# A change to a kernel

A Trainium2 kernel in raw Bass for eight cores. Each change is traced through the code before it is run; then its result is given, and at the end why.

## The inputs

From the reference program:

~~~python
kernel_name = 'mk_recurrent_d1_jaxref_1024_5a69b7'
def setup_inputs(seed: int = 0):
    np.random.seed(seed)
    _w = jnp.asarray
    def _L0_attn_setup():
        import jax, jax.numpy as jnp
        import numpy as np
        N_EMBD = 1024
        N_HEAD = 16
        HEAD_DIM = N_EMBD // N_HEAD
        LATENT_DIM = N_EMBD // 2
        B, T = (4, 2048)
        key = jax.random.key(seed)
        ks = jax.random.split(key, 5)
        def init(k, fan_in, fan_out):
            bound = 1.0 / np.sqrt(fan_in)
            return jax.random.uniform(k, (fan_in, fan_out), jnp.float32, -bound, bound)
        return {'x': jax.random.normal(ks[0], (B, T, N_EMBD), jnp.float32), 'Wc_down': init(ks[1], N_EMBD, LATENT_DIM), 'Wq_up': init(ks[2], LATENT_DIM, N_EMBD), 'Wkv_up': init(ks[3], LATENT_DIM, 2 * HEAD_DIM), 'Wc_proj': init(ks[4], N_EMBD, N_EMBD)}
    _L0_attn_in = _L0_attn_setup()
    def _L0_ffn_setup():
        import jax, jax.numpy as jnp
        import numpy as np
        DIM = 1024
        HIDDEN = 3072
        SCALE = 1.0 / 127.0
        def _dequant(w_int, dtype):
            return w_int.astype(dtype) * jnp.asarray(SCALE, dtype)
        key = jax.random.key(seed)
        k_x, k_g, k_u, k_d = jax.random.split(key, 4)
        x = jax.random.normal(k_x, (4, 2048, DIM), dtype=jnp.float32)
        w_gate = jax.random.randint(k_g, (HIDDEN, DIM), -127, 128, dtype=jnp.int32)
        w_up = jax.random.randint(k_u, (HIDDEN, DIM), -127, 128, dtype=jnp.int32)
        w_down = jax.random.randint(k_d, (DIM, HIDDEN), -127, 128, dtype=jnp.int32)
        return {'x': x, 'w_gate': w_gate, 'w_up': w_up, 'w_down': w_down}
    _L0_ffn_in = _L0_ffn_setup()
    _d = {
        "L0_attn_x": _L0_attn_in["x"],
        "L0_attn_Wc_down": _L0_attn_in["Wc_down"],
        "L0_attn_Wq_up": _L0_attn_in["Wq_up"],
        "L0_attn_Wkv_up": _L0_attn_in["Wkv_up"],
        "L0_attn_Wc_proj": _L0_attn_in["Wc_proj"],
        "L0_ffn_w_gate": _L0_ffn_in["w_gate"],
        "L0_ffn_w_up": _L0_ffn_in["w_up"],
        "L0_ffn_w_down": _L0_ffn_in["w_down"],
    }
    _x0 = _d["L0_attn_x"]
    _d["L0_attn_x"] = jax.random.normal(jax.random.fold_in(jax.random.key(seed), 1), (2, 8192, 1024), dtype=_x0.dtype)
    del _x0
    return _d
~~~

## The kernel

This version passes the check below. Parts that the changes do not touch are left out, as marked.

~~~python
from collections import deque
from contextlib import ExitStack
import numpy as np
import ml_dtypes
import concourse.bass as bass
import concourse.mybir as mybir
from concourse.bass_utils import run_bass_kernel_spmd
F32 = mybir.dt.float32
BF16 = mybir.dt.bfloat16
I32 = mybir.dt.int32
AF = mybir.ActivationFunctionType
ALU = mybir.AluOpType
# ... lines 13 to 16 left out
T = 8192
D = 1024
NH = 16
HD = 64
LAT = 512
FH = 3072
NG = T // 512
DK = D // 128
LK = LAT // 128
FM = FH // 128
# ... lines 27 to 29 left out
NBLK = NG // 4
XR = 4
WR = 3
DR = 9
PR = 7
NPASS = 4
LB = NG - 4
# ... lines 37 to 45 stand in the diff
    def __init__(self, sem, n, t):
        self.sem = sem
        self.n = n
        self.t = t
def x_place(j):
# ... lines 51 to 53 left out
class Plan:
    RATE = {"sync": 250.0, "gpsimd": 170.0}
    LATE = {"tensor": 150.0, "vector": 110.0, "scalar": 200.0, "gpsimd": 150.0, "sync": 0.0}
    def __init__(self):
        self.order = {k: [] for k in ("tensor", "vector", "scalar", "gpsimd", "sync")}
        self.count = {}
        self.at = {}
        self.freed = {}
        self.bank = {}
        self.buf = {}
# ... lines 64 to 70 stand in the diff
        t = self.T[engine]
        for ev in after:
# ... lines 73 to 80 stand in the diff
            t = self.expect(engine, c + (self.LATE[engine] if i else 0.0), after)
        if step is not None:
            self.order[engine].append(step)
        ev = None
        if sem is not None:
            n = self.count[sem] = self.count.get(sem, 0) + by
            ev = Event(sem, n, t + self.LATE[engine])
            self.at[name or step] = ev
        return ev
    def load(self, engine, step, kb, sem, after=()):
# ... lines 91 to 93 left out
        n = self.count[sem] = self.count.get(sem, 0) + 16
        ev = self.at[step] = Event(sem, n, self.dma_t[engine] + 4500.0)
        return ev
def make_plan():
    p = Plan()
    def now():
        return p.T["tensor"]
    def ready(*evs):
        t = 0.0
        for k in evs:
            if k is None:
# ... lines 105 to 111 stand in the diff
    h_free = []
    wd_free = [None] * DR
    x_tok = {}
    x_free = {}
# ... lines 116 to 127 left out
    t_mk = p.load("sync", ("mask",), 64, "mask")
# ... lines 129 to 131 left out
    t_cst = p.step("gpsimd", ("const",), 2100.0, sem="const")
    p.step("scalar", ("table",), 1300.0)
    free_banks = {4: [], 5: [], 7: []}
    def bank_t():
        if not free_banks:
            return INF
        return min(ready(*f) for f in free_banks.values())
    def take(job):
        b = min(free_banks, key=lambda k: ready(*free_banks[k]))
        fr = free_banks.pop(b)
        p.bank[job] = b
        p.freed[job] = fr
        return b, fr
    def give(b, evs):
        free_banks[b] = evs
    teff_tok = []
    def gen_teff():
# ... lines 149 to 157 left out
        for hf in range(2):
# ... lines 159 to 161 left out
            eng, c = ("scalar", 400.0) if hf == 0 else ("vector", 430.0)
# ... lines 163 to 209 left out
    k_tok = {}
    v_tok = {}
    kmx_tok = {}
    q_tok = {}
    bias_tok = {}
# ... lines 215 to 217 left out
    qT_free = [None, None]
    bnd_free = [None, None]
    q_done = set()
    slot_done = set()
    def gen_group(g):
        evs = []
        for jj in range(4):
# ... lines 225 to 234 left out
        yield lambda: 0.0 if g < 4 or g - 2 in q_done else INF
        par = g % 2
        oc = p.step("gpsimd", ("own", g), 1300.0, evs + (own_free[par] if g >= 4 else []), "own")
        own_tok[g] = oc
        if g >= 4:
# ... lines 240 to 253 stand in the diff
        xnT_free[0] = [mm, oc]
        yield lambda: max(ready(ksq), bank_t())
        b, fr = take(("ksum", g))
        mm = pe(("ksum", g), mm_cost(512), [ksq, t_cst] + fr, f"fill{b}")
# ... lines 258 to 264 left out
        b, fr = take(("lat", e))
# ... lines 266 to 276 left out
        for half in range(2):
# ... lines 278 to 287 left out
        q_tok[e] = qe
        sq = p.step("gpsimd", ("sq", e), 2200.0, [qe, sq_free[0]], "sq")
        red = None
        for half in range(2):
# ... lines 292 to 298 left out
        b, fr = take(("turn", e))
# ... lines 300 to 307 left out
        bias_tok[e] = a
        bnd_free[par] = a
    gu_tok = {}
    gu_free = [None] * WR
    wd_tok = {}
# ... lines 313 to 327 left out
    def load_wd(n):
        if n < 24 * NBLK:
            c, s = n % 24, n % DR
            p.before["wd", n] = [wd_free[s], wdb_tok[c] if n >= 24 else None, wd_wb[s]]
            wd_tok[n] = p.load("gpsimd" if n < 24 else "sync", ("wd", n), 512 if n < 24 else 256,
                               f"{'fd' if n < 24 else 'sd'}{s}", p.before["wd", n])
            wd_wb[s] = None
    def keep_wd(n):
        if n < 24:
            s = n % DR
            wdb_tok[n] = wd_wb[s] = p.load("sync", ("wd_out", n), 256, f"wb{s}", [wd_tok[n]])
    own_f_tok = {0: None}
# ... lines 340 to 343 left out
    acc_free = [None] * 4
    acc_open = [False] * 4
# ... lines 346 to 350 left out
    si_free = [None, None]
    fetched = set()
    ends = deque()
    held = [False, False]
# ... lines 355 to 360 stand in the diff
                               [own_spill[4 * b + tt], own_f_free[0]]) for tt in range(4)]
    def own_ready(b):
        if b == 0:
            return ready(*[own_tok.get(g) for g in range(4)])
        if b not in own_f_tok:
            if all(4 * b + tt in own_spill for tt in range(4)):
                load_own(b)
# ... lines 368 to 415 stand in the diff
            gu_free[s] = mm
            load_gu(n + WR)
            if n >= FM - DR and n < FM:
                load_wd(n - FM + DR)
        own_f_free[0] = mm
# ... lines 421 to 465 stand in the diff
            fetch(4 * b + tt, nh)
        steps = [(i, tt) for i in range(8) for tt in range(4)] + [(i, tt) for tt in range(4) for i in range(8, 12)]
        for i, tt in steps:
            n = n0 + i
# ... lines 470 to 474 left out
            bd, fr = bs[tt]
            job = ("sum", b, nh, tt)
            p.before[job] = (h_tok[0], None)
            sem = f"fill{bd}" if i == 11 else "wd_used" if tt == 3 else None
            mm = pe(job + (i,), 2 * mm_cost(512), ([wd_tok[n]] if tt == 0 else []) + ([h_tok[0]] + fr if i == 0 else []),
                    sem, name=job if i == 11 else ("wd_used", n))
# ... lines 481 to 490 left out
    def four_t():
        ts = sorted(ready(*f) for f in free_banks.values())
        return ts[3] if len(ts) > 3 else INF
    def fetch(e, nh):
        q = e % 2
        if e < LB and (e, nh) in s_spill and (e, nh) not in fetched and not held[q]:
            held[q] = True
            fetched.add((e, nh))
            p.before["s_in", e, nh] = si_free[q]
            si_tok[q] = p.load("sync", ("s_in", e, nh), 128, f"si{q}", [s_spill[(e, nh)], si_free[q]])
            p.before["xo", e, nh] = xo_free[q]
            xo_tok[q] = p.load("sync", ("xo", e, nh), 256, f"xo{q}", [xo_free[q]])
    def end_ready(e, nh, tt, half):
        if half == 0 and acc_open[tt]:
            return INF
        if half == 1:
            fetch(e, nh)
            if e < LB and (e, nh) not in fetched or LB <= e < NG - 2 and (e, nh) not in s_spill:
                return INF
        return 0.0
    def down_end(e, nh, tt, acc, bd=None):
# ... lines 512 to 538 left out
        acc_free[tt] = u1
# ... lines 540 to 542 left out
        if direct:
            p.before["u2", e, nh] = t_part
            u2 = p.step("vector", ("u2", e, nh), 690.0, [u1, t_part], "u2")
            over = nu == NU
            last = over and e >= LB and nh == 1
# ... lines 548 to 558 left out
        acc_open[tt] = False
        if tt < 2:
            fetch(e + 2, nh)
    units = p.units
    for e in range(NG):
        for hg in range(NPASS):
            order = [("full", t) for t in range(0, 4 * e, 2)] + [("dA", 4 * e), ("dB", 4 * e + 2)]
            if e == NG - 1 and hg == NPASS - 1:
                order = order[-2:] + order[:-2]
            for i, (kind, t) in enumerate(order):
                units.append((e, hg, kind, t, i == 0, i == len(order) - 1))
    NU = len(units)
# ... lines 571 to 579 left out
    p_tok = {}
    bufs = deque([(0, [t_cst]), (1, [t_cst])])
    av_free = [None]
    def p_prior(u):
        w = p.before["slot", u]
        return (True, None) if w is None else (w in av_tok, av_tok.get(w))
    def unit_t(u):
        e, hg, kind, t, first, last = units[u]
# ... lines 588 to 619 stand in the diff
            return INF
        return max(ready(p_tok.get(u), v_tok.get(t // 4)), ready(*av_free) if first and u else 0.0)
    def emit_av(u):
        e, hg, kind, t, first, last = units[u]
        mm = pe(("av", u), 8 * 30.0, [p_tok[u], v_tok[t // 4]] + (av_free if first else []), "av")
        av_tok[u] = mm
        if last:
            emit_norm(e, hg, mm)
# ... lines 628 to 641 left out
        b, fr = take(("yT", e, r))
        mm = pe(("yT", e, r), 4 * 56.0, [yt, t_id] + fr, f"fill{b}")
        y_free[r] = mm
        epi_done.add((e, r))
        ev = p.step("vector", ("yT", e, r), 430.0, [mm, yT_free[par]], f"read{b}", name=("yT_sb", e, r))
# ... lines 647 to 654 left out
        mm = None
        for nh in range(2):
# ... lines 657 to 687 left out
        def step(self):
            try:
                self.at = next(self.gen)
            except StopIteration:
                self.done = True
# ... lines 693 to 698 left out
    def ffn():
        for b in range(NBLK):
            yield from gen_gu(b)
            for nh in range(2):
                yield from (gen_down_alone(b, nh) if nu == NU else gen_down(b, nh))
    urgent = deque()
    background = deque()
# ... lines 706 to 712 stand in the diff
        yield lambda: ready(x_tok.get(12))
        load_gu(1)
        load_gu(2)
        t_wp[0] = p.load("gpsimd", ("wproj",), 4096, "wproj")
        yield lambda: ready(xn_tok.get(T // 128 - 1))
# ... lines 718 to 720 left out
    work = [Work(queries()), Work(gen_teff()), Work(groups())]
    lazy = Work(ffn())
    bg = [Work(ln_all()), Work(later())]
    def pump():
# ... lines 725 to 727 left out
        while moved:
            moved = False
            for w in list(bg):
                if w.done:
                    bg.remove(w)
                elif p.T["vector"] <= now() + (400.0 if len(xn_tok) >= 4 * PRO else 3000.0) and w.at() <= now() + 400.0:
# ... lines 734 to 812 stand in the diff
    def __init__(self, eng):
        self.eng = eng
        self.met = {}
    def wait_ge(self, sem, n):
        if self.met.get(id(sem), 0) < n:
            self.met[id(sem)] = n
            self.eng.wait_ge(sem, n)
def build_program():
# ... lines 821 to 827 left out
    wgu_d = nc.dram_tensor("wgu", [FM, 128, 2 * D], I32, kind="ExternalInput")
    wd_d = nc.dram_tensor("wd", [24, 128, 1024], I32, kind="ExternalInput")
# ... lines 830 to 843 left out
    teffk = sbuf("teffk", [128, DK, 128], BF16)
    teffv = sbuf("teffv", [128, DK, HD], BF16)
# ... lines 846 to 853 left out
    xnT = sbuf("xnT", [128, DK, 512], BF16)
    own_st = sbuf("own_st", [128, 2, DK, 128], BF16)
    own_f = sbuf("own_f", [128, 4, DK, 128], BF16)
# ... lines 857 to 865 left out
    h_sb = sbuf("h_sb", [128, FM, 512], BF16)
    wgu = sbuf("wgu_sb", [128, WR, 2, DK, 128], BF16)
    wdr = sbuf("wdr", [128, DR, 2, 512], BF16)
# ... lines 869 to 892 left out
    ps = es.enter_context(nc.psum_tensor("ps", [128, 4096], F32))
    def bank(b):
        return ps[:, b * 512:(b + 1) * 512]
# ... lines 896 to 903 left out
    units = p.units
    S = {name: es.enter_context(nc.semaphore(name)) for name in p.count}
    ident = ident_sb[:, 0:128]
    def point(ev):
        return S[ev.sem], ev.n
    def at(*step):
        return point(p.at[step])
# ... lines 911 to 915 left out
    def tensor_program(eng):
        pe = Queue(eng)
        def free(job):
            for ev in p.freed[job]:
                pe.wait_ge(*point(ev))
        for step in p.order["tensor"]:
            kind = step[0]
            if kind == "score":
                u = step[1]
                e, hg, unit, t, first, last = units[u]
                par, sb = e % 2, p.buf[u]
# ... lines 927 to 938 left out
                mm.then_inc(S["score"])
            elif kind == "av":
                u = step[1]
                e, hg, unit, t, first, last = units[u]
# ... lines 943 to 945 left out
                if first and u:
                    pe.wait_ge(*(at("y", e, hg - 1) if hg else at("y", e - 1, NPASS - 1)))
                for i in range(8):
                    tt, o, m = i // 4, i // 2 % 2, i % 2
                    c = AVB * 512 + (2 * m + o) * 65
                    blk = (o * 2 + tt) * 2 + m
# ... lines 952 to 957 stand in the diff
                if k2 == 0:
                    if kind == "gate":
                        pe.wait_ge(*at("gu", n))
                        for tt in range(4):
                            blk = n // FM
                            pe.wait_ge(*(at("own_in", 4 * blk + tt) if blk else at("own", tt)))
                    free((kind, n))
                for k in (2 * k2, 2 * k2 + 1):
# ... lines 966 to 988 stand in the diff
                n = (blk * 2 + nh) * 12 + i
                b = p.bank[job]
                if tt == 0:
                    pe.wait_ge(*at("wd", n))
                if i == 0:
                    pe.wait_ge(*at("h", blk * FM + FM - 1))
# ... lines 995 to 999 left out
                if i == 11:
                    mm.then_inc(S[f"fill{b}"])
                elif tt == 3:
                    mm.then_inc(S["wd_used"])
            elif kind == "xT":
                j = step[1]
                b = p.bank[step]
                pe.wait_ge(*at("xn", j))
                pe.wait_ge(*at("ident"))
                free(step)
                for c in range(DK):
# ... lines 1011 to 1034 stand in the diff
                pe.wait_ge(*at("const"))
                free(step)
                mm = eng.matmul(bank(b), ones_sb[:, :], ksq_sb[:, :], start=True, stop=True)
                mm.then_inc(S[f"fill{b}"])
            elif kind == "lat":
                e, m = step[1:]
                b = p.bank["lat", e]
                if m == 0:
                    pe.wait_ge(*at("own", e))
# ... lines 1044 to 1048 left out
                if m == LK - 1:
                    mm.then_inc(S[f"fill{b}"])
            elif kind == "q":
                e, half, m2 = step[1:]
# ... lines 1053 to 1062 left out
                if m2 == 1:
                    mm.then_inc(S[f"fill{b}"])
            elif kind == "qsum":
                e, half = step[1:]
# ... lines 1067 to 1072 left out
                mm.then_inc(S[f"fill{b}"])
# ... lines 1074 to 1142 left out
        for step in p.order["scalar"]:
# ... lines 1144 to 1214 left out
        for step in p.order["vector"]:
# ... lines 1216 to 1256 left out
                v.tensor_copy(kT[:, g * 512:(g + 1) * 512], bank(p.bank["K", g])).then_inc(S[f"read{p.bank['K', g]}"])
# ... lines 1258 to 1332 left out
                v.tensor_tensor(pv, pv, mk, ALU.mult).then_inc(S["cut_v"])
# ... lines 1334 to 1394 left out
                v.scalar_tensor_tensor(gv, t_sb[:, :], 1.0, gv, ALU.add, ALU.mult).then_inc(S["h1"])
# ... lines 1396 to 1445 left out
    def gpsimd_program(g_eng):
# ... lines 1447 to 1449 left out
        for step in p.order["gpsimd"]:
# ... lines 1451 to 1536 left out
                g_eng.tensor_tensor(pv, pv, mk, ALU.mult).then_inc(S["cut_g"])
# ... lines 1538 to 1551 left out
            elif kind == "wd":
# ... lines 1553 to 1556 left out
                g_eng.dma_start(wdr[:, n % DR, :, :].rearrange("p a c -> p (a c)"),
                                wd_d[n, :, :]).then_inc(S[f"fd{n % DR}"], 16)
            elif kind == "out":
                e, nh, sem = step[1:]
                pool.wait_ge(*at("res", e, nh))
                g_eng.dma_start(out_d[e * 128:(e + 1) * 128, half_row(nh)], acc_sb[:, e % 4, :]).then_inc(S[sem], 16)
# ... lines 1563 to 1576 left out
    def sync_program(s_eng):
        sp = Queue(s_eng)
        for step in p.order["sync"]:
            kind = step[0]
            if kind == "x":
                j = step[1]
                if p.before["x", j] is not None:
                    sp.wait_ge(*point(p.before["x", j]))
                s_eng.dma_start(x_tile(j), xb_d[j * 128:(j + 1) * 128, :]).then_inc(S[f"x{x_place(j)}"], 16)
            elif kind == "xo_last":
                q = step[1]
                sp.wait_ge(*point(p.before["xo_last", q]))
# ... lines 1589 to 1595 left out
            elif kind == "own_out":
                g = step[1]
                sp.wait_ge(*at("own", g))
                s_eng.dma_start(own_d[g, :, :],
                                own_tile(g).rearrange("p k n -> p (k n)")).then_inc(S[f"os{g % 2}"], 16)
# ... lines 1601 to 1607 stand in the diff
                n = step[1]
                for ev in p.before["gu", n]:
                    if ev is not None:
                        sp.wait_ge(*point(ev))
                s_eng.dma_start(wgu[:, n % WR, :, :, :].rearrange("p a k c -> p (a k c)"),
                                wgub_d[n % FM, :, :]).then_inc(S[f"sg{n % WR}"], 16)
            elif kind == "gu_out":
                n = step[1]
                sp.wait_ge(*at("gu", n))
                s_eng.dma_start(wgub_d[n, :, :],
                                wgu[:, n % WR, :, :, :].rearrange("p a k c -> p (a k c)")).then_inc(S[f"gub{n % WR}"], 16)
            elif kind == "wd":
                n = step[1]
                for ev in p.before["wd", n]:
                    if ev is not None:
                        sp.wait_ge(*point(ev))
                s_eng.dma_start(wdr[:, n % DR, :, :].rearrange("p a c -> p (a c)"),
                                wdb_d[n % 24, :, :]).then_inc(S[f"sd{n % DR}"], 16)
            elif kind == "wd_out":
                n = step[1]
                sp.wait_ge(*at("wd", n))
                s_eng.dma_start(wdb_d[n, :, :],
                                wdr[:, n % DR, :, :].rearrange("p a c -> p (a c)")).then_inc(S[f"wb{n % DR}"], 16)
            elif kind == "s_out":
                e, nh = step[1:]
                sp.wait_ge(*at("s", e, nh))
                s_eng.dma_start(s_d[e, :, half_row(nh)], s_st[:, nh, :]).then_inc(S[f"sp{nh}"], 16)
            elif kind == "s_in":
                e, nh = step[1:]
                sp.wait_ge(*at("s_out", e, nh))
                if p.before[step] is not None:
                    sp.wait_ge(*point(p.before[step]))
                s_eng.dma_start(s_in[:, e % 2, :], s_d[e, :, half_row(nh)]).then_inc(S[f"si{e % 2}"], 16)
            elif kind == "xo":
                e, nh = step[1:]
                if p.before[step] is not None:
                    sp.wait_ge(*point(p.before[step]))
                s_eng.dma_start(xo_t[:, e % 2, :], xo_d[e * 128:(e + 1) * 128, half_row(nh)]).then_inc(S[f"xo{e % 2}"], 16)
            elif kind == "out":
                e, nh, sem = step[1:]
                sp.wait_ge(*at("res", e, nh))
                s_eng.dma_start(out_d[e * 128:(e + 1) * 128, half_row(nh)], acc_sb[:, e % 4, :]).then_inc(S[sem], 16)
# ... lines 1650 to 1656 left out
    for u, (e, hg, unit, t, first, last) in enumerate(units):
# ... lines 1658 to 1674 left out
    key = (4 * np.arange(32)[None, :] + np.asarray(cls)[:, None]).reshape(128, 1)
    qry = (4 * np.arange(32) + i)[None, :]
    m32 = (key <= qry).astype(np.float32)
    one = np.concatenate([m32, np.ones((128, 32), np.float32)], axis=1)
    two = np.concatenate([np.zeros((128, 32), np.float32), m32], axis=1)
# ... lines 1680 to 1685 left out
    wgu = np.stack([chunks(wg), chunks(wu)], axis=2).reshape(FM, 128, 2 * D)
# ... lines 1687 to 1714 left out
~~~

## The check

Each version is built for the chip and then run in the instruction-level simulator with its race detector on. The run must end, and the outputs must be finite and agree with the reference within bounds. A version can fail by a data race, a semaphore race, a deadlock, NaN or inf, wrong values, a read of memory that it has not written, or a refusal by the build. The simulator fills memory that was never written with NaN and refuses most reads of bytes that still belong to an earlier tile.

## Change 1, to the kernel above

~~~diff
--- before.py
+++ after.py
@@ -37,9 +37,9 @@
 PRO = 4
 SCALE3 = 0.25 * SIG ** 3
 INF = 1e18
-PE_WORK = 1191e3
-SPARE = 40e3
-KEEP = 5
+KEEP = 4
+SWITCH = 95.0
+MARGIN = 350.0
 AVB = 6
 class Event:
     __slots__ = ("sem", "n", "t")
@@ -64,7 +64,7 @@
         self.slot = {}
         self.before = {}
         self.units = []
-        self.pe_work = 0.0
+        self.mode = "full"
         self.T = {k: 0.0 for k in self.order}
         self.dma_t = {"sync": 0.0, "gpsimd": 0.0}
     def expect(self, engine, cost, after=()):
@@ -73,8 +73,6 @@
             if ev is not None:
                 t = max(t, ev.t)
         self.T[engine] = t + cost
-        if engine == "tensor":
-            self.pe_work += cost
         return t + cost
     def step(self, engine, step, cost=0.0, after=(), sem=None, by=1, name=None):
         for i, c in enumerate(cost if isinstance(cost, list) else [cost]):
@@ -105,7 +103,10 @@
                 return INF
             t = max(t, k.t)
         return t
-    def pe(step, cost, after=(), sem=None, name=None):
+    def pe(step, cost, after=(), sem=None, name=None, mode="full"):
+        if mode != p.mode:
+            p.T["tensor"] += SWITCH
+            p.mode = mode
         return p.step("tensor", step, cost, after, sem, 1, name)
     def mm_cost(cols):
         return max(29.0, cols / 2.4 + 2)
@@ -240,14 +241,22 @@
             own_spill[g] = p.load("sync", ("own_out", g), 256, f"os{par}", [oc])
         yield lambda: max(ready(*teff_tok, *evs) if len(teff_tok) == 2 else INF, bank_t())
         b, fr = take(("K", g))
-        mm = pe(("K", g), DK * mm_cost(512), evs + teff_tok + fr, f"fill{b}")
+        for k2 in range(DK // 2):
+            mm = pe(("K", g, k2), 2 * mm_cost(512), evs + teff_tok + fr if k2 == 0 else [],
+                    f"fill{b}" if k2 == DK // 2 - 1 else None, name=("K", g))
+            if k2 < DK // 2 - 1:
+                yield lambda: 0.0
         kev = p.step("vector", ("K", g), 690.0, [mm], f"read{b}", name=("kT", g))
         give(b, [kev])
         k_tok[g] = kev
         ksq = p.step("gpsimd", ("ksq", g), 1100.0, [kev, ksq_free[0]], "ksq")
         yield lambda: bank_t()
         b, fr = take(("V", g))
-        mm = pe(("V", g), 4 * DK * mm_cost(64), fr, f"fill{b}")
+        for jj in range(4):
+            mm = pe(("V", g, jj), DK * mm_cost(64), fr if jj == 0 else [], f"fill{b}" if jj == 3 else None,
+                    name=("V", g))
+            if jj < 3:
+                yield lambda: 0.0
         vev = p.step("vector", ("V", g), 430.0, [mm, t_cst], f"read{b}", name=("v", g))
         give(b, [vev])
         v_tok[g] = vev
@@ -355,6 +364,7 @@
     kept = {}
     h_tok = [None]
     own_f_free = [None]
+    lazy_mode = ["half"]
     def load_own(b):
         p.before["own_f", b] = own_f_free[0]
         own_f_tok[b] = [p.load("sync", ("own_in", 4 * b + tt), 256, f"ow{tt}",
@@ -368,48 +378,67 @@
             else:
                 return INF
         return ready(*own_f_tok[b])
+    def two_t():
+        ts = sorted(ready(*f) for f in free_banks.values())
+        return ts[1] if len(ts) > 1 else INF
+    def parted(job):
+        return INF if p.order["tensor"][-1][:len(job)] == job else 0.0
     def gen_gu(b):
         for m in range(FM):
             n = b * FM + m
             s = n % WR
             gr = m % 2
+            alone = nu == NU
+            lazy_mode[0] = "full" if alone else "half"
             if m == 0:
-                yield lambda: max(own_ready(b), ready(gu_tok.get(n)), bank_t())
+                yield lambda: max(own_ready(b), ready(gu_tok.get(n)), bank_t() if alone else two_t())
                 if b == 0:
                     own_f_tok[0] = [own_tok[g] for g in range(4)]
             else:
-                yield lambda: max(ready(gu_tok.get(n)), bank_t())
+                yield lambda: max(ready(gu_tok.get(n)), bank_t() if alone else two_t())
             keep_gu(n)
-            bg, fr = take(("gate", n))
-            for k2 in range(DK // 2):
-                mm = pe(("gate", n, k2), 2 * mm_cost(512), [gu_tok[n]] + own_f_tok[b] + fr if k2 == 0 else [],
-                        f"fill{bg}" if k2 == DK // 2 - 1 else None, name=("gate", n))
-                if k2 < DK // 2 - 1:
-                    yield lambda: 0.0
-            alone = nu == NU
             p.before["h1", n] = g_free[gr]
             p.before["tanh", n] = t_free[0]
+            bg, fr = take(("gate", n))
             if alone:
+                for k2 in range(DK // 2):
+                    mm = pe(("gate", n, k2), 2 * mm_cost(512), [gu_tok[n]] + own_f_tok[b] + fr if k2 == 0 else [],
+                            f"fill{bg}" if k2 == DK // 2 - 1 else None, name=("gate", n))
+                    if k2 < DK // 2 - 1:
+                        yield lambda: 0.0
                 th = p.step("scalar", ("tanh_p", n), 480.0, [mm, t_free[0]], "tanh", name=("tanh", n))
                 h1 = p.step("vector", ("h1_p", n), 690.0, [th, g_free[gr]], f"read{bg}", name=("h1", n))
                 give(bg, [h1])
                 t_free[0] = h1
+                yield lambda: bank_t()
+                bu, fr = take(("up", n))
+                for k2 in range(DK // 2):
+                    mm = pe(("up", n, k2), 2 * mm_cost(512), fr if k2 == 0 else [],
+                            f"fill{bu}" if k2 == DK // 2 - 1 else None, name=("up", n))
+                    if k2 < DK // 2 - 1:
+                        yield lambda: 0.0
+                up = mm
             else:
+                bu, fr2 = take(("up", n))
+                for ph in range(2):
+                    if ph:
+                        yield lambda: parted(("gu2", n, 0))
+                    for k2 in range(DK // 2):
+                        end = ph and k2 == DK // 2 - 1
+                        up = pe(("gu2", n, ph, k2), 2 * mm_cost(512),
+                                [gu_tok[n]] + own_f_tok[b] + fr + fr2 if ph + k2 == 0 else [],
+                                f"fill{bu}" if end else None, name=("up", n), mode="half")
+                        if end:
+                            mm = p.step("tensor", None, 4.0, [], f"fill{bg}", name=("gate", n))
+                        elif k2 < DK // 2 - 1:
+                            yield lambda: 0.0
                 gc = p.step("vector", ("gate", n), 690.0, [mm, g_free[gr]], f"read{bg}", name=("gate_sb", n))
                 give(bg, [gc])
                 th = p.step("scalar", ("tanh", n), 480.0, [gc, t_free[0]], "tanh", name=("tanh", n))
-            yield lambda: bank_t()
-            bu, fr = take(("up", n))
-            for k2 in range(DK // 2):
-                mm = pe(("up", n, k2), 2 * mm_cost(512), fr if k2 == 0 else [],
-                        f"fill{bu}" if k2 == DK // 2 - 1 else None, name=("up", n))
-                if k2 < DK // 2 - 1:
-                    yield lambda: 0.0
-            if not alone:
                 h1 = p.step("vector", ("h1", n), 690.0, [th], "h1")
                 t_free[0] = h1
             p.before["h2", n] = list(h_free)
-            h2 = p.step("vector", ("h2", n), 690.0, [h1, mm] + h_free, f"read{bu}", name=("h", n))
+            h2 = p.step("vector", ("h2", n), 690.0, [h1, up] + h_free, f"read{bu}", name=("h", n))
             g_free[gr] = h2
             give(bu, [h2])
             h_tok[0] = h2
@@ -421,45 +450,62 @@
         if b + 1 < NBLK:
             own_ready(b + 1)
     def gen_down(b, nh):
-        mm = None
         n0 = (b * 2 + nh) * 12
         accd = [None] * 4
+        lazy_mode[0] = "half"
         for half in range(2):
-            for tt in range(4):
-                e = 4 * b + tt
-                job = ("down", b, nh, half, tt)
-                yield lambda: max(ready(wd_tok.get(n0 + 6 * half), h_tok[0]), bank_t(), end_ready(e, nh, tt, half))
-                bd, fr = take(job)
-                if half == 0:
-                    acc_open[tt] = True
-                    if tt >= 2:
-                        fetch(e - 2, nh)
-                for i2 in range(6):
-                    n = n0 + 6 * half + i2
-                    if i2 > 0:
-                        yield lambda: ready(wd_tok.get(n))
-                    if tt == 0:
-                        keep_wd(n)
-                        if b + 1 < NBLK:
-                            own_ready(b + 1)
-                    sem = f"fill{bd}" if i2 == 5 else "wd_used" if tt == 3 else None
-                    mm = pe(job + (i2,), 2 * mm_cost(512), [wd_tok[n]] + ([h_tok[0]] + fr if i2 == 0 else []),
-                            sem, name=job if i2 == 5 else ("wd_used", n))
-                    if tt == 3:
-                        wd_free[n % DR] = mm
-                        load_wd(n + DR)
-                p.before[job] = (h_tok[0], acc_free[tt])
-                accd[tt] = p.step("vector", job, 690.0, [mm, acc_free[tt] if half == 0 else accd[tt]],
-                                  f"read{bd}", name=("acc", b, nh, half, tt))
-                if half == 1:
-                    background.append(down_end(e, nh, tt, accd[tt]))
-                give(bd, [accd[tt]])
+            for tp in range(2):
+                tts = (2 * tp, 2 * tp + 1)
+                yield lambda: max(ready(wd_tok.get(n0 + 6 * half), h_tok[0]), two_t(),
+                                  *[end_ready(4 * b + tt, nh, tt, half) for tt in tts])
+                banks = []
+                frs = []
+                for tt in tts:
+                    bd, fr = take(("down", b, nh, half, tt))
+                    banks.append(bd)
+                    frs += fr
+                    if half == 0:
+                        acc_open[tt] = True
+                        if tt >= 2:
+                            fetch(4 * b + tt - 2, nh)
+                for ph in range(2):
+                    for i2 in range(6):
+                        n = n0 + 6 * half + i2
+                        if ph and i2 == 0:
+                            yield lambda: parted(("down2", b, nh, half, tp, 0))
+                        elif i2 or ph:
+                            yield lambda: ready(wd_tok.get(n))
+                        if tp == 0 and ph == 0:
+                            keep_wd(n)
+                            if b + 1 < NBLK:
+                                own_ready(b + 1)
+                        end = ph and i2 == 5
+                        over = tp and ph
+                        mm = pe(("down2", b, nh, half, tp, ph, i2), 2 * mm_cost(512),
+                                [wd_tok[n]] + ([h_tok[0]] + frs if ph + i2 == 0 else []),
+                                f"fill{banks[1]}" if end else "wd_used" if over else None,
+                                name=("down", b, nh, half, tts[1]) if end else ("wd_used", n), mode="half")
+                        if end:
+                            mm2 = mm
+                            mm = p.step("tensor", None, 4.0, [], f"fill{banks[0]}", name=("down", b, nh, half, tts[0]))
+                        if over:
+                            wd_free[n % DR] = mm
+                            load_wd(n + DR)
+                for tt, bd, m1 in zip(tts, banks, (mm, mm2)):
+                    job = ("down", b, nh, half, tt)
+                    p.before[job] = (h_tok[0], acc_free[tt])
+                    accd[tt] = p.step("vector", job, 690.0, [m1, acc_free[tt] if half == 0 else accd[tt]],
+                                      f"read{bd}", name=("acc", b, nh, half, tt))
+                    if half == 1:
+                        background.append(down_end(4 * b + tt, nh, tt, accd[tt]))
+                    give(bd, [accd[tt]])
         if nh == 1:
             h_free[0] = mm
             del h_free[1:]
     def gen_down_alone(b, nh):
         mm = None
         n0 = (b * 2 + nh) * 12
+        lazy_mode[0] = "full"
         yield lambda: max(ready(wd_tok.get(n0), h_tok[0]), four_t())
         bs = [take(("sum", b, nh, tt)) for tt in range(4)]
         for tt in range(2):
@@ -588,32 +634,25 @@
         if not p_prior(u)[0]:
             return INF
         return max(ready(k_tok.get(t // 4), q_tok.get(e)), ready(bias_tok.get(e)) - 1500.0)
-    def emit_scores(us):
-        jobs = []
-        p.T["tensor"] += 94.0
-        for u in us:
-            e, hg, kind, t, first, last = units[u]
-            w = 64 if kind == "dB" else 128
-            sb, fr = bufs.popleft()
-            p.buf[u] = sb
-            p.freed["score", u] = fr
-            mm = pe(("score", u), 2 * (2.0 + w / 1.2), fr + [k_tok[t // 4], q_tok[e]], "score")
-            jobs.append((u, sb, mm))
-        p.T["tensor"] += 104.0
-        for u, sb, mm in jobs:
-            e, hg, kind, t, first, last = units[u]
-            ex = p.step("scalar", ("exp", u), 632.0 if kind == "dB" else 996.0,
-                        [mm, p_prior(u)[1], bias_tok[e], t_cst if kind == "dB" else None], "exp")
-            bufs.append((sb, [ex]))
-            p.at["p", u] = ex
-            if kind != "full":
-                on_v = max(p.T["vector"], ex.t) <= max(p.T["gpsimd"], ex.t) + 700.0
-                ex = p.step("vector" if on_v else "gpsimd", ("cut", u), 430.0 if on_v else 1150.0, [ex, t_mk],
-                            "cut_v" if on_v else "cut_g", name=("p", u))
-            p_tok[u] = ex
-            if last and hg == NPASS - 1:
-                qT_free[e % 2] = bufs[-1][1][0]
-                slot_done.add(e)
+    def emit_score(u):
+        e, hg, kind, t, first, last = units[u]
+        w = 64 if kind == "dB" else 128
+        sb, fr = bufs.popleft()
+        p.buf[u] = sb
+        p.freed["score", u] = fr
+        mm = pe(("score", u), 2 * (2.0 + w / 1.2), fr + [k_tok[t // 4], q_tok[e]], "score", mode="half")
+        ex = p.step("scalar", ("exp", u), 632.0 if kind == "dB" else 996.0,
+                    [mm, p_prior(u)[1], bias_tok[e], t_cst if kind == "dB" else None], "exp")
+        bufs.append((sb, [ex]))
+        p.at["p", u] = ex
+        if kind != "full":
+            on_v = max(p.T["vector"], ex.t) <= max(p.T["gpsimd"], ex.t) + 700.0
+            ex = p.step("vector" if on_v else "gpsimd", ("cut", u), 430.0 if on_v else 1150.0, [ex, t_mk],
+                        "cut_v" if on_v else "cut_g", name=("p", u))
+        p_tok[u] = ex
+        if last and hg == NPASS - 1:
+            qT_free[e % 2] = bufs[-1][1][0]
+            slot_done.add(e)
     def av_t(u):
         e, hg, kind, t, first, last = units[u]
         if last and e > 0 and (e - 1, hg // 2) not in epi_done:
@@ -706,7 +745,6 @@
     t_wp = [None]
     nu = 0
     na = 0
-    nbuf = 2
     def later():
         yield lambda: ready(x_tok.get(8))
         load_gu(0)
@@ -734,79 +772,79 @@
                     w.step()
                     moved = True
                     break
+    buffers_out = False
     while True:
         pump()
         while urgent:
             work.insert(0, Work(urgent.popleft()))
         work = [w for w in work if not w.done]
         t0 = now()
-        best = None
-        def offer(at, what):
-            nonlocal best
-            if at < INF and (best is None or best[0] > t0) and (best is None or at < best[0]):
-                best = (max(at, t0) if at > t0 else t0, what)
-        if nu < NU:
-            short = units[nu][0] < 4 or any(w.at() < t0 + 2000.0 for w in work)
-            if nbuf == 2 and not short and 4 in free_banks and 5 in free_banks:
-                ev = free_banks.pop(4) + free_banks.pop(5)
-                bufs.appendleft((2, ev))
-                nbuf = 3
-            elif nbuf == 3 and short:
-                i = [sb for sb, fr in bufs].index(2)
-                give(4, bufs[i][1])
-                give(5, bufs[i][1])
-                del bufs[i]
-                nbuf = 2
-        single = lazy.done or nbuf == 2 and (NU - nu) * 985.0 + SPARE > PE_WORK - p.pe_work + (NU - nu) * 100.0
-        if nu < NU:
-            n = 0
-            at = 0.0
-            while n < nbuf and nu + n < NU and unit_t(nu + n) < INF:
-                tn = max(unit_t(nu + n), ready(*bufs[n][1]))
-                if n >= (1 if single else 2) and tn > t0:
-                    break
-                at = max(at, tn)
-                n += 1
-            if n >= 2 or n and (single or nu + n == NU or units[nu + n][0] > units[nu][0]):
-                offer(at, ("s", n))
-        kept_av = 0
-        while na + kept_av < nu and av_t(na + kept_av) <= t0 and not units[na + kept_av][5]:
-            kept_av += 1
-        if na < nu and (kept_av >= KEEP or units[min(na + kept_av, NU - 1)][5]):
-            offer(av_t(na), ("v", na))
-        for w in work:
-            offer(w.at(), ("w", w))
-        if not lazy.done:
-            offer(lazy.at(), ("w", lazy))
-        if na < nu:
-            offer(av_t(na), ("v", na))
-        if nu == NU and nbuf:
-            nbuf = 0
+        if nu == NU and not buffers_out:
+            buffers_out = True
             for sb, fr in bufs:
                 give(2 * sb, fr)
                 give(2 * sb + 1, fr)
             continue
-        if best is None:
-            live = [w for w in bg if not w.done and w.at() < INF]
-            if live:
-                live[0].step()
-                continue
-            assert na == NU and lazy.done and not work, (nu, na, lazy.done, len(work))
-            break
-        kind, what = best[1]
-        if best[0] > t0:
-            live = [w for w in bg if not w.done and w.at() <= best[0] and p.T["vector"] <= best[0]]
-            if live:
-                live[0].step()
-                continue
-        if kind == "s":
-            emit_scores(range(nu, nu + what))
-            nu += what
-        elif kind == "v":
-            emit_av(what)
+        at_s = max(unit_t(nu), ready(*bufs[0][1])) if nu < NU else INF
+        blocked = nu < NU and not p_prior(nu)[0]
+        stock = 0
+        while na + stock < nu and av_t(na + stock) <= t0:
+            stock += 1
+        at_v = av_t(na) if na < nu else INF
+        at_w, w_next = INF, None
+        for w in work:
+            if w.at() < INF and (w_next is None or at_w > t0 and w.at() < at_w):
+                at_w, w_next = w.at(), w
+        at_l = INF if lazy.done else lazy.at()
+        lazy_full = lazy_mode[0] == "full"
+        short = nu < NU and units[nu][0] < 5
+        act_left = p.T["scalar"] - t0
+        full = [(at_v, "v"), (at_w, "w")]
+        half = [(at_s, "s")] + ([] if lazy_full else [(at_l, "l")])
+        if lazy_full:
+            full.append((at_l, "l"))
+        pick = None
+        if p.mode == "half":
+            if at_s <= t0:
+                pick = "s"
+            elif stock >= KEEP or blocked and at_v <= t0:
+                pick = "v"
+            elif short and at_w <= t0:
+                pick = "w"
+            elif not lazy_full and at_l <= t0:
+                pick = "l"
+        else:
+            if at_s <= t0 and act_left < MARGIN + 400.0:
+                pick = "s"
+            elif at_v <= t0 and (stock > 1 or not at_w <= t0):
+                pick = "v"
+            elif at_w <= t0:
+                pick = "w"
+        if pick is None:
+            cand = (half + full) if p.mode == "half" else (full + half)
+            when, pick = min(cand, key=lambda c: max(c[0], t0))
+            if when >= INF:
+                live = [w for w in bg if not w.done and w.at() < INF]
+                if live:
+                    live[0].step()
+                    continue
+                assert na == NU and lazy.done and not work, (nu, na, lazy.done, len(work))
+                break
+            if when > t0:
+                live = [w for w in bg if not w.done and w.at() <= when and p.T["vector"] <= when]
+                if live:
+                    live[0].step()
+                    continue
+        if pick == "s":
+            emit_score(nu)
+            nu += 1
+        elif pick == "v":
+            emit_av(na)
             na += 1
+        elif pick == "w":
+            w_next.step()
         else:
-            what.step()
+            lazy.step()
     p.step("sync", ("end",))
     return p
 class Queue:
@@ -952,6 +990,49 @@
                     mm = eng.matmul(ps[:, c:c + 65], pv[:, blk * 128:(blk + 1) * 128], vaug[:, t + tt, 0:65],
                                     start=first and i == 0, stop=last and tt == 1, skip_group_check=True)
                 mm.then_inc(S["av"])
+            elif kind == "gu2":
+                n, ph, k2 = step[1:]
+                s, bg, bu = n % WR, p.bank["gate", n], p.bank["up", n]
+                if ph + k2 == 0:
+                    pe.wait_ge(*at("gu", n))
+                    for tt in range(4):
+                        blk = n // FM
+                        pe.wait_ge(*(at("own_in", 4 * blk + tt) if blk else at("own", tt)))
+                    free(("gate", n))
+                    free(("up", n))
+                low, high = (bu, bg) if ph else (bg, bu)
+                for k in (2 * k2, 2 * k2 + 1):
+                    opens, ends = ph == 0 and k == 0, ph == 1 and k == DK - 1
+                    m_low = eng.matmul(bank(low), wgu[0:64, s, ph, k, :], own_f[0:64, :, k, :],
+                                       start=opens, stop=ends)
+                    m_high = eng.matmul(bank(high), wgu[64:128, s, 1 - ph, k, :], own_f[64:128, :, k, :],
+                                        start=opens, stop=ends)
+                if ph == 1 and k2 == DK // 2 - 1:
+                    m_low.then_inc(S[f"fill{bu}"])
+                    m_high.then_inc(S[f"fill{bg}"])
+            elif kind == "down2":
+                blk, nh, half, tp, ph, i2 = step[1:]
+                n = (blk * 2 + nh) * 12 + 6 * half + i2
+                job = [("down", blk, nh, half, 2 * tp + i) for i in range(2)]
+                pe.wait_ge(*at("wd", n))
+                if ph + i2 == 0:
+                    pe.wait_ge(*at("h", blk * FM + FM - 1))
+                    free(job[0])
+                    free(job[1])
+                t_low, t_high = 2 * tp + ph, 2 * tp + 1 - ph
+                b_low, b_high = p.bank[job[ph]], p.bank[job[1 - ph]]
+                for j in range(2):
+                    m = 12 * half + 2 * i2 + j
+                    opens, ends = ph == 0 and i2 + j == 0, ph == 1 and i2 + j == 6
+                    m_low = eng.matmul(bank(b_low), h_sb[0:64, m, t_low * 128:(t_low + 1) * 128],
+                                       wdr[0:64, n % DR, j, :], start=opens, stop=ends)
+                    m_high = eng.matmul(bank(b_high), h_sb[64:128, m, t_high * 128:(t_high + 1) * 128],
+                                        wdr[64:128, n % DR, j, :], start=opens, stop=ends)
+                if ph == 1 and i2 == 5:
+                    m_low.then_inc(S[f"fill{b_low}"])
+                    m_high.then_inc(S[f"fill{b_high}"])
+                elif ph == 1 and tp == 1:
+                    m_high.then_inc(S["wd_used"])
             elif kind in ("gate", "up"):
                 n, k2 = step[1:]
                 b, s, a = p.bank[kind, n], n % WR, 0 if kind == "gate" else 1
@@ -966,23 +1047,6 @@
                     mm = eng.matmul(bank(b), wgu[:, s, a, k, :], own_f[:, :, k, :], start=k == 0, stop=k == DK - 1)
                 if k2 == DK // 2 - 1:
                     mm.then_inc(S[f"fill{b}"])
-            elif kind == "down":
-                blk, nh, half, tt, i2 = step[1:]
-                job = step[:5]
-                n = (blk * 2 + nh) * 12 + 6 * half + i2
-                b = p.bank[job]
-                pe.wait_ge(*at("wd", n))
-                if i2 == 0:
-                    pe.wait_ge(*at("h", blk * FM + FM - 1))
-                    free(job)
-                for j in range(2):
-                    m = 12 * half + 2 * i2 + j
-                    mm = eng.matmul(bank(b), h_sb[:, m, tt * 128:(tt + 1) * 128], wdr[:, n % DR, j, :],
-                                    start=i2 + j == 0, stop=i2 == 5 and j == 1)
-                if i2 == 5:
-                    mm.then_inc(S[f"fill{b}"])
-                elif tt == 3:
-                    mm.then_inc(S["wd_used"])
             elif kind == "sum":
                 blk, nh, tt, i = step[1:]
                 job = step[:4]
@@ -1011,24 +1075,28 @@
                     mm = eng.transpose(bank16(b)[:, c * 128:(c + 1) * 128], xn[:, j % 4, c * 128:(c + 1) * 128], ident)
                 mm.then_inc(S[f"fill{b}"])
             elif kind == "K":
-                g = step[1]
-                b = p.bank[step]
-                for jj in range(4):
-                    pe.wait_ge(*at("xnT", 4 * g + jj))
-                pe.wait_ge(*at("teff_sb", 0))
-                pe.wait_ge(*at("teff_sb", 1))
-                free(step)
+                g, k2 = step[1:]
+                b = p.bank["K", g]
+                if k2 == 0:
+                    for jj in range(4):
+                        pe.wait_ge(*at("xnT", 4 * g + jj))
+                    pe.wait_ge(*at("teff_sb", 0))
+                    pe.wait_ge(*at("teff_sb", 1))
+                    free(("K", g))
+                for k in (2 * k2, 2 * k2 + 1):
+                    mm = eng.matmul(bank(b), teffk[:, k, :], xnT[:, k, :], start=k == 0, stop=k == DK - 1)
+                if k2 == DK // 2 - 1:
+                    mm.then_inc(S[f"fill{b}"])
+            elif kind == "V":
+                g, jj = step[1:]
+                b = p.bank["V", g]
+                if jj == 0:
+                    free(("V", g))
                 for k in range(DK):
-                    mm = eng.matmul(bank(b), teffk[:, k, :], xnT[:, k, :], start=k == 0, stop=k == DK - 1)
-                mm.then_inc(S[f"fill{b}"])
-            elif kind == "V":
-                b = p.bank[step]
-                free(step)
-                for jj in range(4):
-                    for k in range(DK):
-                        mm = eng.matmul(bank(b)[:, jj * 64:(jj + 1) * 64], xnT[:, k, jj * 128:(jj + 1) * 128],
-                                        teffv[:, k, :], start=k == 0, stop=k == DK - 1)
-                mm.then_inc(S[f"fill{b}"])
+                    mm = eng.matmul(bank(b)[:, jj * 64:(jj + 1) * 64], xnT[:, k, jj * 128:(jj + 1) * 128],
+                                    teffv[:, k, :], start=k == 0, stop=k == DK - 1)
+                if jj == 3:
+                    mm.then_inc(S[f"fill{b}"])
             elif kind == "ksum":
                 b = p.bank[step]
                 pe.wait_ge(*at("ksq", step[1]))
@@ -1601,7 +1669,7 @@
             elif kind == "own_in":
                 g = step[1]
                 sp.wait_ge(*at("own_out", g))
-                sp.wait_ge(*at("up", g // 4 * FM - 1))
+                sp.wait_ge(*point(p.before["own_f", g // 4]))
                 s_eng.dma_start(own_f[:, g % 4, :, :].rearrange("p k n -> p (k n)"),
                                 own_d[g, :, :]).then_inc(S[f"ow{g % 4}"], 16)
             elif kind == "gu":
~~~

### Trace

1. The hunks, in order:
- Constants: PE_WORK and SPARE go, KEEP becomes 4, SWITCH and MARGIN come in.
- Plan and `pe`: `pe_work` becomes `mode`, which adds planned time.
- K and V are split into 4 pieces each.
- `two_t` and `parted` are new.
- `gen_gu` gains a paired form, `gu2`, with two banks and 64-row operands.
- `gen_down` becomes `down2`, two token tiles and two banks at a time.
- `emit_scores` becomes `emit_score`, and the third score buffer (banks 4, 5) goes.
- The main planning loop is rewritten.
- The tensor handlers follow: `gu2`, `down2`, K, V.
- The `own_in` wait moves from `at("up", ...)` to `p.before["own_f", ...]`.

2. K. The plan emits ("K", g, 0..3), and only k2 = 3 increments `fill{b}`, under `name=("K", g)`. The handler does matmuls k = 0,1 / 2,3 / 4,5 / 6,7, with start at k = 0 and stop at 7. The increment sits on the last. The waits on xnT, teff_sb and the bank are kept in k2 == 0, ahead of the others in the same queue. The bank is looked up as `p.bank["K", g]`, the key given to `take`. Other instructions can now come between pieces. Could they overwrite xnT? `xnT_free[0] = [mm, oc]` is set only after V's last piece, so the next group is held back. Closed.

3. V. Pieces jj = 0..3 write columns 0-63, 64-127, 128-191 and 192-255 of one bank, each with its own start. Each start clears the bank's written-bits, but the preceding column group has ended by then, so no add follows on the cleared bits. `fill{b}` rises once, at jj = 3, matching the plan. Correct.

4. `gu2` arithmetic. In ph 0, low is bg and high is bu: the low matmul takes rows 0-63 of `wgu[..., 0, k, :]` (gate) into bg, and the high one takes rows 64-127 of `wgu[..., 1, k, :]` (up) into bu. In ph 1, low is bu with index 1 (up, rows 0-63) and high is bg with index 0 (gate, rows 64-127). Each bank receives both halves of its own product over k = 0..7. `opens` holds for each bank's first matmul only, and `ends` for its last. Operands start at partitions 0 and 64 on both sides, which are allowed row positions, and N is 512 fp32, one bank. Values are right.

5. `gu2` semaphores. The plan counts `fill{bu}` as ("up", n), then `fill{bg}` as ("gate", n) through `p.step("tensor", None, ...)`, which adds no step to the order. The handler puts bu on m_low and bg on m_high. Does an increment on m_low cover bu's earlier high-row writes? The Trainium skill (TensorE page) states that MATMULs start and end in program order, so the ph 0 writes have ended. `gu_free[s] = mm` and `own_f_free[0] = mm` take the gate event, on the very last matmul, so every reader of the slot is covered.

6. Does the phase switch put two row tiles into one bank at once? The last ph 0 high matmul writes bu, and the first ph 1 low matmul writes bu from the other row tile. The PSUM page of the Trainium skill warns that this collides. The code has `yield lambda: parted(("gu2", n, 0))`, which is INF while the last tensor step is that phase. Some other step must therefore stand between. A K, V, av or projection step uses the full rows. A score occupies both row tiles, so the ph 1 low matmul comes behind the score's low one, by which time the high stream of the pair is over. The lazy generator is single, so the step between cannot be another `gu2`. Closed by `parted`.

7. `down2`. For tp = 0: ph 0 has t_low = 0 into job[0] and t_high = 1 into job[1]; ph 1 has t_low = 1 into job[1] and t_high = 0 into job[0]. `ends` needs i2 + j == 6, met only by i2 = 5, j = 1; `opens` only by 0 + 0. m runs 12*half to 12*half + 11. Banks: the plan gives `fill{banks[1]}` to tile 1 and `fill{banks[0]}` to tile 0; the handler's ph 1 b_low is job[1] = banks[1], on m_low. `zip(tts, banks, (mm, mm2))` pairs them the same way. The names ("down", b, nh, half, tt) exist for both tiles.

8. Ring of wd: DR = 9, and six slots are needed through both pairs. A slot is freed only for tp = 1, ph = 1, by `wd_used` on m_high, the later reader, or by the final fill at i2 = 5. For half 1, entries n0+9..n0+11 need n0..n0+2 freed, which happens at the end of half 0. `keep_wd` runs at the first use, after the token exists. Closed.

9. `own_in`. The former wait was on ("up", n), which in paired form is m_low, with m_high still reading own_f after it. The new wait is `p.before["own_f", g // 4]`, set in `load_own` from `own_f_free[0]`. `load_own(b + 1)` is reached only after `gen_gu(b)` has set it, so it is not None for b >= 1. This hazard is met and covered.

10. Banks. During attention the free ones are 4, 5, 7; a paired job takes two and leaves one. The old code, with its third score buffer, left only bank 7, so one-bank work was possible there. Score buffers 0 and 1 use banks 0-3 and are given back once by `buffers_out`. `emit_score` keeps the freed list, the exp event, the cut and `qT_free`.

11. `end_ready` is now asked for two tiles at once: `held` indices are e % 2, different within a pair (0 and 1), and the next pair's fetch waits on background endings. No circular need is visible.

12. Can `parted` leave the planner with nothing to pick? If scores, av and other work are all used up while a paired phase 0 was the last step, every time is INF and the assertion `assert na == NU and lazy.done` stops the build. `gen_gu` goes over to the single form per m once nu == NU, and av and epilogue work outlast one such job. A `gen_down` chosen just before nu == NU has up to four pairs, 24 matmul pairs each at about 0.43 us, some 40 us, which could outlast that tail. Whether the plan lands there depends on planned times and on lines left out, and cannot be settled here.

13. Weighing: values, semaphores and slot reuse agree everywhere traced. The riskiest new access is the swap of row tiles into one bank, closed by `parted`. The remaining doubt is the planning assertion at the tail of attention, which is possible rather than certain. The forecast is a pass.

Verdict before the run: it passes the check (chance of passing: 75 in 100).

### Result

The version failed with a data race.

~~~text
PsumBankConflict: PSUM bank conflict (core 0): PE WRITE(ps) and the earlier PE WRITE(ps) both use PSUM bank 7, partitions 0-31, and nothing orders them: the earlier instruction is PE instruction #2588 and engine PE is only synchronized with PE instructions through #2568. PSUM collision: two Tensor Engine matmuls from different row tiles (stationary operands at SBUF partitions 64 and 0, tiling mode 64x128) write the same PSUM bank quadrant (partitions 0-127 and 0-127) without ordering. The PE array runs different row tiles of one tiling mode concurrently; on trn2 this is NRT error 1004 (PSUM_COLLISION) at 4 or more fp32 columns per matmul and silently wrong sums at 1-2 columns.
Prior Instruction I-2977 :  PE Matmult out=[dt.float32@ps_set+3584:[[4096, 128], [1, 512]]] in=[dt.bfloat16@own_f_set+263040:[[4096, 64], [1024, 4], [1, 128]], dt.bfloat16@wgu_sb_set+395136:[[6144, 64], [1, 128]]] start_tensor_calc=False stop_tensor_calc=False tile_size=(64, 128) tile_position=(64, 0) 
Current Instruction I-2983 :  PE Matmult out=[dt.float32@ps_set+3584:[[4096, 128], [1, 512]]] in=[dt.bfloat16@own_f_set:[[4096, 64], [1024, 4], [1, 128]], dt.bfloat16@wgu_sb_set+1024:[[6144, 64], [1, 128]]] start_tensor_calc=False stop_tensor_calc=False tile_size=(64, 128) tile_position=(0, 0) 
~~~

## Trying a fix

The message names two PE writes of bank 7 (offset 3584). I-2977 reads `own_f` and `wgu` from partition 64 at k = 7, index 1: the last high matmul of phase 0 in `gu2`, writing the up product. I-2983 reads them from partition 0 at k = 0, index 1: the first low matmul of phase 1, PE instruction #2588. PE's own waits reach only #2568. `low, high = (bu, bg) if ph else (bg, bu)` swaps row tiles between the banks, and step 6 took `parted` for an ordering. It only places a step between, and queue order does not order different row tiles of one tiling mode. `down2` swaps likewise. The last high matmul of phase 0 must raise a semaphore, and phase 1 must wait for it; a wait at the swap covers both banks.

~~~diff
--- before.py
+++ after.py
@@ -428,5 +428,6 @@
                         up = pe(("gu2", n, ph, k2), 2 * mm_cost(512),
                                 [gu_tok[n]] + own_f_tok[b] + fr + fr2 if ph + k2 == 0 else [],
-                                f"fill{bu}" if end else None, name=("up", n), mode="half")
+                                f"fill{bu}" if end else "part_end" if k2 == DK // 2 - 1 else None,
+                                name=("up", n) if end else None, mode="half")
                         if end:
                             mm = p.step("tensor", None, 4.0, [], f"fill{bg}", name=("gate", n))
@@ -484,6 +485,7 @@
                         mm = pe(("down2", b, nh, half, tp, ph, i2), 2 * mm_cost(512),
                                 [wd_tok[n]] + ([h_tok[0]] + frs if ph + i2 == 0 else []),
-                                f"fill{banks[1]}" if end else "wd_used" if over else None,
-                                name=("down", b, nh, half, tts[1]) if end else ("wd_used", n), mode="half")
+                                f"fill{banks[1]}" if end else "wd_used" if over else "part_end" if i2 == 5 else None,
+                                name=("down", b, nh, half, tts[1]) if end else ("wd_used", n) if over else None,
+                                mode="half")
                         if end:
                             mm2 = mm
@@ -1001,4 +1003,6 @@
                     free(("gate", n))
                     free(("up", n))
+                if ph == 1 and k2 == 0:
+                    pe.wait_ge(*at("gu2", n, 0, DK // 2 - 1))
                 low, high = (bu, bg) if ph else (bg, bu)
                 for k in (2 * k2, 2 * k2 + 1):
@@ -1011,4 +1015,6 @@
                     m_low.then_inc(S[f"fill{bu}"])
                     m_high.then_inc(S[f"fill{bg}"])
+                elif k2 == DK // 2 - 1:
+                    m_high.then_inc(S["part_end"])
             elif kind == "down2":
                 blk, nh, half, tp, ph, i2 = step[1:]
@@ -1020,4 +1026,6 @@
                     free(job[0])
                     free(job[1])
+                if ph == 1 and i2 == 0:
+                    pe.wait_ge(*at("down2", blk, nh, half, tp, 0, 5))
                 t_low, t_high = 2 * tp + ph, 2 * tp + 1 - ph
                 b_low, b_high = p.bank[job[ph]], p.bank[job[1 - ph]]
@@ -1034,4 +1042,6 @@
                 elif ph == 1 and tp == 1:
                     m_high.then_inc(S["wd_used"])
+                elif i2 == 5:
+                    m_high.then_inc(S["part_end"])
             elif kind in ("gate", "up"):
                 n, k2 = step[1:]
~~~

The wait covers every matmul up to the end of phase 0, so both banks are ordered before their row tiles swap, in `gu2` and `down2`. Each phase 0 adds exactly one planned and one issued count, earlier in the same queue, so no deadlock arises. Planned times and step order stay as they were, so the planner's assertion is not newly at risk. One more semaphore is used. A fault later in the run could still have been hidden. Chance of passing: 84 in 100.

The patched version passed the check.

The run confirms that a wait at each swap clears the race; the patched version was not run on a chip. The patch cures the fault and keeps the paired form. The `down2` hunks were not tested alone. The cause gives "PE instruction #2588" to I-2983; in the message it is the earlier instruction, I-2977. `parted` stays, though it is no longer needed for order.

## Why change 1 failed

The rule is in the message and on the PSUM page of the Trainium skill: software must synchronize different row tiles that share a bank. Before the change `wgu[:, s, a, k, :]` and `h_sb[:, m, ...]` gave each bank to matmuls on all rows, so queue order was enough.

A true overlap harms a chip: error 1004 at 512 columns. Whether this pair overlaps there is not run.

The trace in hindsight. Step 6 asked the right question and closed it wrongly: "A score occupies both row tiles, so the ph 1 low matmul comes behind the score's low one, by which time the high stream of the pair is over." Being behind the low stream was taken as proof about the high stream. `parted` compares plan entries and emits nothing.

Step 7 checked `down2`'s sums but not the same swap there, `b_low, b_high = p.bank[job[ph]], p.bank[job[1 - ph]]`.

Step 12 miscounted: `2 * mm_cost(512)`, about 0.43 us, is planned for two pairs of matmuls, so two token tiles take 12 steps, about 5.2 us, and the four such jobs of one `gen_down` about 20.7 us, not 40. The assertion it feared was not met, since a program was built. The patched version keeps `parted` and every planned time, so its plan keeps the same order.

Step 13 repeats step 6's conclusion, that the swap of row tiles is "closed by `parted`", and is false with it.

To carry over. When a change splits a contraction into row tiles and lets two of them write one PSUM bank in turn, look for a semaphore wait or an explicit drain between the last write of one row tile and the first of the other; a planner rule that places another step between them is neither.
